# A change to a kernel

A Trainium2 kernel in raw Bass. Each change is traced through the code before it is run; then its result is given, and at the end why.

## The inputs

From the reference program:

~~~python
kernel_name = 'mk_recurrent_d2_jaxref_r8_1ae5a8'
~~~

The reference program's inputs, by name, type and shape:

~~~text
L0_attn_x: float32 [4, 1024, 256]
L0_attn_wq: float32 [256, 256]
L0_attn_wk: float32 [256, 256]
L0_attn_wv: float32 [256, 256]
L0_attn_wo: float32 [256, 256]
L0_ffn_w1: float32 [704, 256]
L0_ffn_w2: float32 [704, 256]
L0_ffn_w3: float32 [256, 704]
L1_attn_W_attn: float32 [256, 768]
L1_attn_b_attn: float32 [768]
L1_attn_W_proj: float32 [256, 256]
L1_attn_b_proj: float32 [256]
L1_ffn_w_gate: float32 [256, 1024]
L1_ffn_w_up: float32 [256, 1024]
L1_ffn_w_down: float32 [1024, 256]
~~~

## The kernel

This version passes the check below. Parts that the changes do not touch are left out, as marked.

~~~python
from contextlib import ExitStack
import concourse.bass as bass
from concourse import mybir
F32 = mybir.dt.float32
F32R = mybir.dt.float32r
BF16 = mybir.dt.bfloat16
ALU = mybir.AluOpType
ACT = mybir.ActivationFunctionType
AX = mybir.AxisListType
P = 128
BANK = 512
B, T, D = 4, 1024, 256
HEADS, DH = 16, 16
KI = D // P
TILES = T // P
HG = 4
GROUPS = HEADS // HG
# ... lines 18 to 23 left out
SPLITS = 96
# ... lines 25 to 32 left out
BASE = 512
# ... lines 34 to 37 left out
class SplitWeights:
    def __init__(self, nc, name, matrices):
# ... lines 40 to 45 left out
        self.high_done = nc.alloc_semaphore(f"{name}_high_done")
        self.low_done = nc.alloc_semaphore(f"{name}_low_done")
    def load(self, sp):
        for (dram, _, _, at, w), s in zip(self.pieces, self.loaded):
            sp.dma_start(self.raw[:, at:at + w], dram).then_inc(s, 16)
    def scalar(self, act):
        for (_, high, _, at, w), s in zip(self.pieces, self.loaded):
            act.wait_ge(s, 16)
            self.nc.scalar.activation(high, self.raw[:, at:at + w], ACT.Copy).then_inc(self.high_done, 1)
# ... lines 55 to 60 left out
    def vector(self, dve, i):
        _, high, low, at, w = self.pieces[i]
        dve.wait_ge(self.high_done, i + 1)
        self.nc.vector.tensor_tensor(low, self.raw[:, at:at + w], high.bitcast(F32),
                                     ALU.subtract).then_inc(self.low_done, 1)
    def ready(self, engine):
        engine.wait_ge(self.low_done, len(self.pieces))
class TernaryWeights:
# ... lines 69 to 87 left out
    def load(self, sp):
        raw = self.areas()[0]
        for (dram, _, at, w), s in zip(self.pieces, self.loaded):
            sp.dma_start(raw[:, at:at + w], dram).then_inc(s, 16)
# ... lines 92 to 120 left out
    def vector(self, dve, i):
        raw, second, _, _, above, below = self.areas()
        _, out, at, w = self.pieces[i]
        cols = slice(at, at + w)
        self.nc.vector.tensor_scalar(second[:, cols], raw[:, cols], below[:, i:i + 1], None,
                                     ALU.is_lt).then_inc(self.below_done, 1)
        dve.wait_ge(self.below_done, i + 1)
        self.nc.vector.scalar_tensor_tensor(out, raw[:, cols], above[:, i:i + 1], second[:, cols],
                                            ALU.is_gt, ALU.subtract).then_inc(self.parts_done, 1)
    def ready(self, engine):
        engine.wait_ge(self.parts_done, self.n)
def layer_norm(nc, dve, k, section, sems, bufs):
    x_loaded, bn_done, stats_done, rstd_done, xn_done, stood_alone, turned = sems
    x_in, xn, bn, mv, var_eps, rstd = bufs
    if section == 0:
        dve.wait_ge(x_loaded, BASE + (k + 1) * 16)
    if section < 2:
        for i in (2 * section, 2 * section + 1):
            nc.vector.bn_stats(bn[:, i], x_in[:, i]).then_inc(bn_done, 1)
# ... lines 140 to 149 left out
    if section >= 2:
        for i in (2 * section - 4, 2 * section - 3):
            ins = nc.vector.tensor_scalar(xn[:, i], x_in[:, i], mv[:, i, 0:1], rstd[:, i:i + 1],
                                          ALU.subtract, ALU.mult)
        if section == 3:
            ins.then_inc(xn_done, 1)
def ffn_pass(nc, known, layer, x_dram, g_dram, weights, w_up_parts, w_down_parts, consts):
# ... lines 157 to 159 left out
    BT = BANK // P
# ... lines 161 to 163 left out
    with ExitStack() as ctx:
# ... lines 165 to 170 left out
        x_in = sb("x_in", [P, BT, D], F32)
# ... lines 172 to 176 left out
        minus_half = sb("minus_half", [P, BT], F32)
        xT = [sb(f"xT{i}", [P, 2, KI, BANK], F32R) for i in range(2)]
        act_gate = sb("act_gate", [P, 2, BANK], F32)
        hid = sb("hid", [P, 2, NCH, BANK], F32)
        hT = [sb(f"hT{i}", [P, 2, NCH, BANK], F32R) for i in range(2)]
        sig = sb("sig", [P, 2, BANK], F32)
        g_out = sb("g_out", [P, BT, D], F32)
        if sparse:
            mag = sb("mag", [P, NCH, BANK], F32)
            beats = sb("beats", [P, 6, BANK], BF16)
            votes = sb("votes", [P, 4, BANK], BF16)
            half_votes = sb("half_votes", [P, 4, BANK], BF16)
        ps_up = ctx.enter_context(nc.psum_tensor(f"f{layer}_ps_up", [P, 4, BANK], F32))
        ps_xT = ctx.enter_context(nc.psum_tensor(f"f{layer}_ps_xT", [P, KI, BANK], F32))
        ps_down = ctx.enter_context(nc.psum_tensor(f"f{layer}_ps_down", [P, 2, BANK], F32))
        weights.raw = sb("raw", [P, weights.columns], F32)[:]
        weights.total = ps_down[:, 0]
        x_loaded, bn_done, stats_done, rstd_done, xn_done = (
            sem("x_loaded"), sem("bn_done"), sem("stats_done"), sem("rstd_done"), sem("xn_done"))
        half_set, stood_alone = sem("half_set"), sem("stood_alone")
        turned, xT_high, xT_ready = sem("turned"), sem("xT_high"), sem("xT_ready")
        gate_full, up_full, gate_taken, hid_done = sem("gate_full"), sem("up_full"), sem("gate_taken"), sem("hid_done")
        mag_done, beats_done, votes_done, kept = sem("mag_done"), sem("beats_done"), sem("votes_done"), sem("kept")
        high_done, low_done = sem("high_done"), sem("low_done")
        down_done, sig_done, g_done, g_stored = sem("down_done"), sem("sig_done"), sem("g_done"), sem("g_stored")
        block = ctx.enter_context(nc.Block())
        ident = consts[:, C_IDENT:C_IDENT + P]
        def n_par(half, m):
            return (half * NCH + m) % 2
        x_v = x_dram.rearrange("(k i p) d -> k p i d", i=BT, p=P)
        g_v = g_dram.rearrange("(k i p) d -> k p i d", i=BT, p=P)
        def rows(v, k):
            return v[bass.ds(k, 1)].rearrange("o p i d -> p (o i) d")
        def over_blocks(engine, periods):
            periods(0, 0, "first")
            with engine.Fori(0, BLOCKS // 2 - 1) as i:
                periods(i * 2 + 1, 1, "body")
                periods(i * 2 + 2, 0, "body")
# ... lines 215 to 220 stand in the diff
                sp.wait_ge(xn_done, BASE + k)
                sp.dma_start(x_in[:], rows(x_v, k)).then_inc(x_loaded, 16)
# ... lines 223 to 230 stand in the diff
                body(k)
                store(k - 3)
            store(BLOCKS - 3)
            store(BLOCKS - 2)
            store(BLOCKS - 1)
            sp.wait_ge(g_stored, BASE + 16 * BLOCKS)
        @block.gpsimd
        def _(pool):
            nc.gpsimd.memset(minus_half[:], -0.5).then_inc(half_set, 1)
            pool.wait_ge(half_set, BASE + 1)
            def inverse_deviation(k):
                pool.wait_ge(stats_done, BASE + k * 5 + 5)
                nc.gpsimd.tensor_tensor(rstd[:], var_eps[:], minus_half[:], ALU.pow).then_inc(rstd_done, 1)
            def low_parts(k, half):
                for m in range(NCH):
                    n = k * 2 * NCH + half * NCH + m
                    w = MEMB[half * NCH + m]
                    pool.wait_ge(high_done, BASE + n + 1)
                    nc.gpsimd.tensor_tensor(hT[1][0:w, half, m], hid[0:w, half, m], hT[0][0:w, half, m].bitcast(F32),
                                            ALU.subtract).then_inc(low_done, 1)
            def periods(k, odd, kind):
                if kind != "last":
                    inverse_deviation(k + 1)
                if kind != "first":
                    low_parts(k - 1, 1)
                low_parts(k, 0)
            inverse_deviation(0)
            over_blocks(pool, periods)
            low_parts(BLOCKS - 1, 1)
        @block.scalar
        def _(act):
            def take_xT(k, odd):
                for ki in range(KI):
                    act.wait_ge(turned, BASE + k * KI + ki + 1)
                    if ki == 0:
                        act.wait_ge(up_full, BASE + (k - 1) * 2 * NCH)
                    nc.scalar.activation(xT[0][:, odd, ki], ps_xT[:, ki], ACT.Copy).then_inc(xT_high, 1)
            def chunk_gate(k, half, m):
# ... lines 269 to 281 left out
            def high_part(k, half, m):
# ... lines 283 to 287 left out
                nc.scalar.activation(hT[0][0:w, half, m], hid[0:w, half, m], ACT.Copy).then_inc(high_done, 1)
# ... lines 289 to 316 left out
            weights.scalar(act)
# ... lines 318 to 322 left out
        ln_sems = (x_loaded, bn_done, stats_done, rstd_done, xn_done, stood_alone, turned)
        ln_bufs = (x_in, xn, bn, mv, var_eps, rstd)
        @block.vector
        def _(dve):
            def low_xT(k, odd):
                for ki in range(KI):
                    dve.wait_ge(xT_high, BASE + k * KI + ki + 1)
                    nc.vector.tensor_tensor(xT[1][:, odd, ki], ps_xT[:, ki], xT[0][:, odd, ki].bitcast(F32),
                                            ALU.subtract).then_inc(xT_ready, 1)
            def hidden(k, half, m):
# ... lines 333 to 336 left out
                dve.wait_ge(low_done, BASE + (k * 2 + half - 2) * NCH + m + 1)
                nc.vector.tensor_tensor(hid[0:w, half, m], ps_up[0:w, 2 * n_par(half, m) + 1],
                                        act_gate[0:w, n_par(half, m)], ALU.mult).then_inc(hid_done, 1)
            def two_of_four(k, half, section):
# ... lines 341 to 348 left out
                if section == 1:
                    dve.wait_ge(beats_done, BASE + q * 6 + 6)
                    first = [(0, 1, ALU.add), (3, 0, ALU.subtract), (5, 1, ALU.subtract), (2, 4, ALU.add)]
                    for c, (i, j, op) in enumerate(first):
                        nc.vector.tensor_tensor(half_votes[:, c], beats[:, i], beats[:, j], op).then_inc(votes_done, 1)
                if section == 2:
                    second = [(2, ALU.add), (4, ALU.add), (3, ALU.subtract), (5, ALU.add)]
# ... lines 356 to 386 left out
            weights.ones(dve)
            for m in range(4):
                layer_norm(nc, dve, 0, m, ln_sems, ln_bufs)
            weights.vector_begin(dve)
            low_xT(0, 0)
            for i in range(len(weights.pieces)):
                weights.vector(dve, i)
# ... lines 394 to 400 left out
        def _(pe):
# ... lines 402 to 423 left out
            def down(k, half):
                q = k * 2 + half
                pe.wait_ge(low_done, BASE + (q + 1) * NCH)
# ... lines 427 to 447 left out
            weights.tensor(pe)
            turn(0)
            weights.ready(pe)
# ... lines 451 to 453 left out
SLOTS = 48
LEAD = 18
LN_WORK = {(0, 19): ("aggregate", 0, 0), (1, 4): ("aggregate", 1, 0)}
# ... lines 457 to 474 left out
PART_SLOTS = ((23, 27, 31, 35), (17, 21, 25, 29))
# ... lines 476 to 484 left out
def paced():
# ... lines 486 to 490 left out
    load = [tile_width(tile) + 64 for tile in range(SLOTS)]
    scale = sum(load) / sum(map(sum, shares))
    beside, tile, done, share = [], 0, 0, 0
    for own, v_own in shares:
        here = []
        for upto in (share + own + v_own / 2, share + own + v_own):
            here.append([])
            while tile < SLOTS and done + load[(tile + LEAD) % SLOTS] / 2 <= upto * scale:
                done += load[(tile + LEAD) % SLOTS]
# ... lines 500 to 534 left out
PER = len(order_of("body"))
def attention_pass(nc, known, layer, x_dram, g_dram, out_dram, stack_dram, weights, w_parts, w_out_parts, gammas, consts,
# ... lines 537 to 539 left out
    HT = TILES // 2
# ... lines 541 to 543 left out
    with ExitStack() as ctx:
# ... lines 545 to 552 left out
        x_in = sb("x_in", [P, HT, D], F32)
# ... lines 554 to 559 left out
        qk = sb("qk", [P, 2, BANK], F32)
        rest = sb("rest", [P, 2, BANK], F32)
        parts = sb("parts", [P, 2, 3, T], BF16)
        q_stack = sb("q_stack", [P, HEADS, T], BF16)
        k_stack = sb("k_stack", [P, HEADS, T], BF16)
        v = sb("v", [P, TILES, HEADS, VW], F32)
# ... lines 566 to 578 left out
        x_old = sb("x_old", [P, 4, D], F32)
# ... lines 580 to 585 left out
        weights.raw = probs[:].rearrange("p n w -> p (n w)")[:, 0:weights.columns]
        weights.total = ps_exp[:, 0]
        x_loaded, bn_done, stats_done, rstd_done, xn_done = (
            sem("x_loaded"), sem("bn_done"), sem("stats_done"), sem("rstd_done"), sem("xn_done"))
        x_1_loaded = sem("x_1_loaded")
        const_set, dve_set, stood_alone = sem("const_set"), sem("dve_set"), sem("stood_alone")
        small_full = sem("small_full")
        xT_high, xT_ready = sem("xT_high"), sem("xT_ready")
        qk_ready, high_done, rest_done, mid_done, low_done = (
            sem("qk_ready"), sem("high_done"), sem("rest_done"), sem("mid_done"), sem("low_done"))
# ... lines 596 to 602 left out
        pv_turned, inverted, pair_done, turned_back = sem("pv_turned"), sem("inverted"), sem("pair_done"), sem("turned_back")
        attn_high, attn_ready = sem("attn_high"), sem("attn_ready")
        ends_loaded = [sem("ends_loaded_even"), sem("ends_loaded_odd")]
        out_stored = [sem("out_stored_even"), sem("out_stored_odd")]
        s_done, gated, x_added = sem("s_done"), sem("gated"), sem("x_added")
        block = ctx.enter_context(nc.Block())
        ident = consts[:, C_IDENT:C_IDENT + P]
        x_half = x_dram.rearrange("(k i p) d -> k p i d", i=HT, p=P)
        x_pair = x_dram.rearrange("(k i p) d -> k p i d", i=2, p=P)
        g_pair = g_dram.rearrange("(k i p) d -> k p i d", i=2, p=P)
        out_pair = out_dram.rearrange("(k i p) d -> k p i d", i=2, p=P)
        def rows(view, k):
            return view[bass.ds(k, 1)].rearrange("o p i d -> p (o i) d")
        def pair_of(buf, i):
            return buf[:, 2 * (i % 2):2 * (i % 2) + 2]
        def flat(ap):
            return ap.rearrange("p i d -> p (i d)")
        order = {"before": BEFORE, "first": order_of("first"), "body": order_of("body"),
                 "last": order_of("last"), "behind": OUTS}
        def small_count(kind, it, key):
            n = order[kind].index(key) + 1
            if kind == "before":
                return n
            n = n + len(BEFORE)
            if kind == "first":
                return n
            n = n + len(order["first"])
            if kind == "behind":
                return n + (B - 2) * PER + len(order["last"])
            return n + (it - 1) * PER
        def small_bank(kind, item):
            return (ps_pv if kind == "before" and BEFORE.index(item) % 2 else ps_small)[:, 0]
        def group_no(b, g):
            return b * GROUPS + g
        def step_no(b, g, s):
            return group_no(b, g) * len(STEPS) + s
        def width(t, j):
            start = max(j * P, t * BANK)
# ... lines 641 to 651 stand in the diff
            def store_parts(b, c):
                sp.wait_ge(low_done, BASE + (b * KI + c) * 4 + 4)
                sp.wait_ge(stack_loaded[c], BASE + b * 192)
                sp.dma_start(stack_dram[c].rearrange("q w p t -> p q w t"), parts[:]).then_inc(parts_stored, 16)
            def load_stack(b, c):
                sp.wait_ge(parts_stored, BASE + (b * KI + c + 1) * 16)
                sp.wait_ge(pv_done, BASE + step_no(b - 1, 2 * c + 1, len(STEPS) - 1) + 1)
                for s in range(SPLITS // DH):
                    for dst, w, which in ((q_stack, 0, Q_PARTS[s]), (k_stack, 1, K_PARTS[s])):
                        sp.dma_start(dst[s * DH:(s + 1) * DH, c * HC:(c + 1) * HC, :],
                                     stack_dram[c, w, which].rearrange("(h d) t -> d h t", d=DH)).then_inc(stack_loaded[c], 16)
            def load_max(b, g):
                if g == 0:
                    sp.wait_ge(const_set, BASE + CONSTS_SET)
                sp.wait_ge(maxT_ready, BASE + group_no(b, g) + 1)
                for h in range(HG):
                    sp.dma_start(q_stack[MAX_AT:P, g * HG + h, :],
                                 maxT[h * MAXROWS:(h + 1) * MAXROWS, :]).then_inc(maxT_loaded, 16)
            def load_ends(b, i):
                sp.wait_ge(out_stored[i % 2], BASE + (b * 2 + i // 2) * 16)
                sp.dma_start(pair_of(x_old, i), rows(x_pair, b * 4 + i)).then_inc(ends_loaded[i % 2], 16)
                sp.dma_start(pair_of(g_in, i), rows(g_pair, b * 4 + i)).then_inc(ends_loaded[i % 2], 16)
            def store_ends(b, i):
                sp.wait_ge(x_added, BASE + b * 4 + i + 1)
                sp.dma_start(rows(out_pair, b * 4 + i), pair_of(x_old, i)).then_inc(out_stored[i % 2], 16)
            def sequence(b, kind):
                more = kind != "last"
                if more:
                    load_x(b + 1, 0)
                if kind != "first":
                    load_stack(b, 1)
                    store_ends(b - 1, 2)
                    store_ends(b - 1, 3)
                else:
                    sp.wait_ge(xT_ready, BASE + 2 * KI)
                load_ends(b, 0)
                load_ends(b, 1)
                if more:
                    load_x(b + 1, 1)
                load_max(b, 1)
                if more:
                    store_parts(b + 1, 0)
                load_max(b, 2)
                if more:
                    load_stack(b + 1, 0)
                    store_parts(b + 1, 1)
                load_max(b, 3)
                store_ends(b, 0)
                if more:
                    load_max(b + 1, 0)
# ... lines 702 to 709 stand in the diff
            load_max(0, 0)
            sequence(0, "first")
            with sp.Fori(1, B - 1) as b:
                sequence(b, "body")
            sequence(B - 1, "last")
            store_ends(B - 1, 2)
# ... lines 716 to 721 stand in the diff
            pool.wait_ge(const_set, BASE + 1)
# ... lines 723 to 741 stand in the diff
                pool.wait_ge(exp_done, BASE + step_no(b, g, s) * HG + HG)
                pool.sem_inc(stood_alone, 1)
                block_ = probs[:, at:at + HG, 0:P]
                nc.gpsimd.affine_select(block_, block_, [[0, HG], [1, P]], ALU.is_ge, zero, base=0,
                                        channel_multiplier=-1).then_inc(masked, 1)
            def split_max(b, g):
                gn = group_no(b, g)
                pool.wait_ge(max_step, BASE + gn * 4 + 1)
                pool.wait_ge(maxT_ready, BASE + gn)
                pool.sem_inc(stood_alone, 1)
                top = max_parts[:].rearrange("p i h w -> p h i w")
                nc.gpsimd.tensor_copy(top[:, :, :, 0], max_tmp[:, 0]).then_inc(max_step, 1)
                pool.wait_ge(max_step, BASE + gn * 4 + 2)
                nc.gpsimd.tensor_tensor(max_tmp[:, 1], max_tmp[:, 0], top[:, :, :, 0], ALU.subtract).then_inc(max_step, 1)
                pool.wait_ge(max_step, BASE + gn * 4 + 3)
                pool.sem_inc(stood_alone, 1)
                nc.gpsimd.tensor_copy(top[:, :, :, 1], max_tmp[:, 1]).then_inc(max_step, 1)
                pool.wait_ge(max_step, BASE + gn * 4 + 4)
                nc.gpsimd.tensor_tensor(top[:, :, :, 2], max_tmp[:, 1], top[:, :, :, 1], ALU.subtract).then_inc(max_split, 1)
            def normalise(b, g, t):
                no = group_no(b, g) * 2 + t
                pool.wait_ge(inverted, BASE + no + 1)
                pool.wait_ge(turned_back, BASE + (b * KI + g // 2) * 2 + t - 1)
                nc.gpsimd.tensor_tensor(pair[:, t, :, g % 2], turned[:, :, 0:DH],
                                        inverse[:].unsqueeze(2).broadcast_to([P, BLKS, DH]),
                                        ALU.mult).then_inc(pair_done, 1)
            def low_attention(b, c, t):
                no = (b * KI + c) * 2 + t
                pool.wait_ge(attn_high, BASE + no + 1)
                cols = slice(t * BANK, (t + 1) * BANK)
                nc.gpsimd.tensor_tensor(attn[1][:, c, cols], attn_raw[:], attn[0][:, c, cols].bitcast(F32),
                                        ALU.subtract).then_inc(attn_ready, 1)
            def add(b, i):
                no = b * 4 + i
                pool.wait_ge(ends_loaded[i % 2], BASE + (b * 2 + i // 2 + 1) * 32)
                pool.wait_ge(s_done, BASE + no + 1)
                gate, new = flat(pair_of(g_in, i)), flat(pair_of(x_old, i))
                nc.gpsimd.tensor_tensor(gate, s_scaled[:, i % 2], gate, ALU.mult).then_inc(gated, 1)
                pool.wait_ge(gated, BASE + no + 1)
                nc.gpsimd.tensor_tensor(new, gate, new, ALU.add).then_inc(x_added, 1)
            def sequence(b, kind):
                at, last = small_work(kind), kind == "last"
                for g in range(GROUPS):
                    bg, gg = (b, g - 1) if g else (b - 1, GROUPS - 1)
                    for n in range(SLOTS):
                        item = at[g].get(n, ("",))
                        if not last and LN_WORK.get((g, n), ("",))[0] == "aggregate":
                            inverse_deviation(b + 1, LN_WORK[g, n][1])
                        if n == TURN_SLOT:
                            normalise(b, g, 0)
                        if n == TURN_SLOT - BEHIND and (g or kind != "first"):
# ... lines 793 to 801 stand in the diff
                            low_attention(bg, gg // 2, 1)
                        if n == SPLIT_MAX_SLOT and not (last and g == GROUPS - 1):
                            split_max(b + (g + 1) // GROUPS, (g + 1) % GROUPS)
                        if item[0] == "o":
                            add(owner(item, b), item[1])
                        if n % HG == HG - 1 and n // HG in DIAGONAL:
                            mask(b, g, n // HG)
            nc.gpsimd.memset(q_stack[SPLITS:P].bitcast(F32), 0.0).then_inc(const_set, 1)
            pool.wait_ge(const_set, BASE + 2)
            inverse_deviation(0, 0)
            inverse_deviation(0, 1)
# ... lines 813 to 823 stand in the diff
                sequence(b, "body")
            sequence(B - 1, "last")
            normalise(B - 1, GROUPS - 1, 1)
            low_attention(B - 1, 1, 1)
            for _, i in OUTS:
                add(B - 1, i)
        @block.scalar
        def _(act):
            def take_xT(sec, it, b, u, ki):
                act.wait_ge(small_full, BASE + small_count(sec, it, ("x", u, ki)))
                nc.scalar.activation(xT[0][:, ki, u * BANK:(u + 1) * BANK], small_bank(sec, ("x", u, ki)),
                                     ACT.Copy).then_inc(xT_high, 1)
            def take_qk(sec, it, b, what, c, u):
                n = (2 if what == "k" else 0) + u
                no = (b * KI + c) * 4 + n
                act.wait_ge(small_full, BASE + small_count(sec, it, (what, c, u)))
                act.wait_ge(rest_done, BASE + no - 1)
                scale, bias = 1.0, 0.0
                if what == "q":
                    scale = s_qscale if layer == 0 else DH ** -0.5
                if biased:
                    at = (S_QB if what == "q" else S_KB) + c
                    bias = small[:, at:at + 1]
                src = small_bank(sec, (what, c, u))
                nc.scalar.activation(qk[:, n % 2], src, ACT.Identity, scale=scale, bias=bias).then_inc(qk_ready, 1)
                w, cols = n // 2, slice((n % 2) * BANK, (n % 2 + 1) * BANK)
                act.wait_ge(parts_stored, BASE + (b * KI + c) * 16)
                act.wait_ge(qk_ready, BASE + no + 1)
                nc.scalar.activation(parts[:, w, 0, cols], src, ACT.Identity, scale=scale,
                                     bias=bias).then_inc(high_done, 1)
            def middle_part(b, c, n):
                no = (b * KI + c) * 4 + n
                w, cols = n // 2, slice((n % 2) * BANK, (n % 2 + 1) * BANK)
                act.wait_ge(rest_done, BASE + no + 1)
                nc.scalar.activation(parts[:, w, 1, cols], rest[:, n % 2], ACT.Copy).then_inc(mid_done, 1)
            def take_v(sec, it, b, c, u):
                act.wait_ge(small_full, BASE + small_count(sec, it, ("v", c, u)))
                act.wait_ge(pv_done, BASE + step_no(b - 1, 2 * c + 1, len(STEPS) - 1) + 1)
                act.wait_ge(const_set, BASE + CONSTS_SET)
# ... lines 863 to 874 left out
            def exponential(b, g, n):
                s, h = n // HG, n % HG
                no = step_no(b, g, s) * HG + h
                _, w = width(*STEPS[s])
                act.wait_ge(exp_full, BASE + no + 1)
                act.wait_ge(pv_done, BASE + step_no(b, g, s) + 1 - RP // HG)
                nc.scalar.activation(probs[:, n % RP, 0:w], ps_exp[:, n % NE, 0:w], ACT.Exp).then_inc(exp_done, 1)
            def sequence(b, kind):
                at, last = small_work(kind), kind == "last"
                for g in range(GROUPS):
                    for n in range(SLOTS):
# ... lines 886 to 888 left out
                        if g in (1, 2) and n in PART_SLOTS[g - 1] and not last:
                            middle_part(b + 1, g - 1, PART_SLOTS[g - 1].index(n))
# ... lines 891 to 897 left out
            def small_item(sec, it, key, b):
# ... lines 899 to 901 left out
                elif kind in "qk":
# ... lines 903 to 907 left out
            weights.scalar(act)
            for key in BEFORE:
                small_item("before", 0, key, 0)
                if key[0] in "qk":
                    middle_part(0, key[1], (2 if key[0] == "k" else 0) + key[2])
            sequence(0, "first")
            with act.Fori(1, B - 1) as b:
                sequence(b, "body")
# ... lines 916 to 918 left out
        def _(dve):
            nc.vector.memset(mask_add[:, 0:BANK - P], 0.0).then_inc(dve_set, 1)
            nc.vector.tensor_copy(mask_add[:, BANK - P:BANK], consts[:, C_MAXMASK:C_MAXMASK + P]).then_inc(dve_set, 1)
            nc.vector.tensor_copy(ident_b[:], ident).then_inc(dve_set, 1)
            nc.vector.memset(max_in[:], LOWEST).then_inc(dve_set, 1)
            dve.wait_ge(dve_set, BASE + 4)
            weights.ones(dve)
            def statistics(b, u, i, x_half=x_in, loaded=None):
                if i == 0:
                    dve.wait_ge(*(loaded or (x_loaded, BASE + (b * 2 + u) * 16)))
                nc.vector.bn_stats(bn[:, i], x_half[:, i]).then_inc(bn_done, 1)
            def aggregate(b, u):
                no = b * 2 + u
                dve.wait_ge(bn_done, BASE + no * 4 + 4)
# ... lines 933 to 935 left out
                dve.wait_ge(stats_done, BASE + no * 5 + 4)
                nc.vector.tensor_scalar(var_eps[:], mv[:, :, 1], EPS_LN, None, ALU.add).then_inc(stats_done, 1)
            def norm(b, u, i, x_half=x_in):
                if i == 0:
                    dve.wait_ge(rstd_done, BASE + b * 2 + u + 1)
                ins = nc.vector.tensor_scalar(x_half[:, i], x_half[:, i], mv[:, i, 0:1], rstd[:, i:i + 1],
                                              ALU.subtract, ALU.mult)
                if i == HT - 1:
                    ins.then_inc(xn_done, 1)
            def low_xT(sec, it, b, u, ki):
                no = (b * 2 + u) * KI + ki
                dve.wait_ge(xT_high, BASE + no + 1)
                cols = slice(u * BANK, (u + 1) * BANK)
                nc.vector.tensor_tensor(xT[1][:, ki, cols], small_bank(sec, ("x", u, ki)), xT[0][:, ki, cols].bitcast(F32),
                                        ALU.subtract).then_inc(xT_ready, 1)
# ... lines 951 to 959 left out
            def maximum(b, g, tile):
                no = group_no(b, g) * SLOTS + tile
# ... lines 962 to 965 left out
                dve.wait_ge(max_full, BASE + no + 1)
# ... lines 967 to 982 left out
            def turn(b, g, t):
                no = group_no(b, g) * 2 + t
                dve.wait_ge(pv_done, BASE + step_no(b, g, 3 if t == 0 else 11) + 1)
                dve.wait_ge(pair_done, BASE + no)
                nc.vector.transpose(turned[:].rearrange("p k c -> p (k c)"), ps_pv[:, 0]).then_inc(pv_turned, 1)
                dve.wait_ge(pv_turned, BASE + no + 1)
# ... lines 989 to 993 left out
            def scale_out(sec, it, b, i):
                no = b * 4 + i
                dve.wait_ge(small_full, BASE + small_count(sec, it, ("o", i)))
                dve.wait_ge(gated, BASE + no - 1)
# ... lines 998 to 1012 left out
                elif kind == "o":
                    scale_out(sec, it, b, key[1])
            def sequence(b, kind):
                at, last = small_work(kind), kind == "last"
                for g in range(GROUPS):
                    bg, gg = (b, g - 1) if g else (b - 1, GROUPS - 1)
                    for n in range(SLOTS):
                        if n in at[g]:
                            small_item(kind, b, at[g][n], owner(at[g][n], b))
                        if not last and (g, n) in LN_WORK:
                            what, u, i = LN_WORK[g, n]
                            if what == "statistics":
                                statistics(b + 1, u, i)
                            elif what == "aggregate":
                                aggregate(b + 1, u)
                            else:
                                norm(b + 1, u, i)
                        if n == TURN_SLOT:
                            turn(b, g, 0)
                        if n == BACK_SLOT and g % 2:
                            turn_back(b, g // 2, 0)
                        if n == TURN_SLOT - BEHIND and (g or kind != "first"):
                            turn(bg, gg, 1)
                        if n == BACK_SLOT - BEHIND and (g == 2 or (g == 0 and kind != "first")):
                            turn_back(bg, gg // 2, 1)
                        for ahead, mg, tile in lead_tiles(g, n, 0) + lead_tiles(g, n, 1):
                            if last and ahead:
                                continue
                            maximum(b + ahead, mg, tile)
                            if tile == SLOTS - 1:
                                negate_max(b + ahead, mg)
            for u, x_half in enumerate((x_in, x_old)):
                for i in range(HT):
                    statistics(0, u, i, x_half, ((x_loaded, x_1_loaded)[u], BASE + 16))
                aggregate(0, u)
                for i in range(HT):
                    norm(0, u, i, x_half)
            weights.vector_begin(dve)
            for n, (_, u, ki) in enumerate(NORM):
# ... lines 1052 to 1058 stand in the diff
                maximum(0, 0, tile)
            negate_max(0, 0)
            for tile in range(LEAD):
                maximum(0, 1, tile)
            sequence(0, "first")
            with dve.Fori(1, B - 1) as b:
                sequence(b, "body")
            sequence(B - 1, "last")
            turn(B - 1, GROUPS - 1, 1)
            turn_back(B - 1, 1, 1)
            for _, i in OUTS:
                scale_out("behind", B - 1, B - 1, i)
        @block.tensor
        def _(pe):
            def taken(item, b):
                kind = item[0]
                if kind == "x":
                    return xT_ready, (b * 2 + item[1]) * KI + item[2] + 1
                if kind in "qk":
                    return high_done, (b * KI + item[1]) * 4 + (2 if kind == "k" else 0) + item[2] + 1
                if kind == "v":
                    return v_ready, (b * KI + item[1]) * 2 + item[2] + 1
                if kind == "m":
                    return maxT_ready, group_no(b, item[1]) + 1
                return s_done, b * 4 + item[1] + 1
            def project(out, b, what, c, u):
                pe.wait_ge(xT_ready, BASE + (b + 1) * 2 * KI)
                for ki in range(KI):
                    for n, (wp, xp) in enumerate(passes):
                        ins = nc.tensor.matmul(out, w_parts[wp][:, "qk".index(what), ki, c * P:(c + 1) * P],
                                               xT[xp][:, ki, u * BANK:(u + 1) * BANK],
                                               start=(ki == 0 and n == 0), stop=(ki == KI - 1 and n == len(passes) - 1))
                ins.then_inc(small_full, 1)
            def values(out, c, u):
                for i in range(HT):
                    tile = slice((u * HT + i) * P, (u * HT + i + 1) * P)
                    for ki in range(KI):
                        for n, (wp, xp) in enumerate(passes):
                            ins = nc.tensor.matmul(out[:, i * P:(i + 1) * P], xT[xp][:, ki, tile],
# ... lines 1098 to 1101 left out
            def turn_x(out, b, u, ki, x_half=x_in):
                pe.wait_ge(xn_done, BASE + b * 2 + u + 1)
                for i in range(HT):
                    ins = nc.tensor.transpose(out[:, i * P:(i + 1) * P], x_half[:, i, ki * P:(ki + 1) * P], ident)
# ... lines 1106 to 1113 left out
            def project_out(out, b, i):
                pe.wait_ge(attn_ready, BASE + (b * KI + KI - 1) * 2 + i // 2 + 1)
                for j in range(2):
                    tile = slice((2 * i + j) * P, (2 * i + j + 1) * P)
# ... lines 1118 to 1123 left out
            def small_item(item, b, before, section="body"):
# ... lines 1125 to 1129 left out
                if kind == "x":
                    turn_x(out, b, item[1], item[2], x_old if item[1] and section == "before" else x_in)
                elif kind in "qk":
# ... lines 1133 to 1139 left out
            def max_tile(b, g, tile):
                no = group_no(b, g) * SLOTS + tile
# ... lines 1142 to 1146 left out
                pe.wait_ge(max_taken, BASE + no - NM + 1)
                nc.tensor.matmul(ps_max[:, tile % NM, 0:w], q_stack[0:MAX_AT, head, i * P:(i + 1) * P],
                                 k_stack[0:MAX_AT, head, piece * BANK:piece * BANK + w],
                                 start=True, stop=True).then_inc(max_full, 1)
            def scores(b, g, n):
# ... lines 1152 to 1155 left out
                no = step_no(b, g, s) * HG + h
                if n == 0:
                    pe.wait_ge(maxT_loaded, BASE + (group_no(b, g) + 1) * 64)
                pe.wait_ge(exp_done, BASE + no - NE + 1)
                nc.tensor.matmul(ps_exp[:, n % NE, 0:w], k_stack[:, head, j * P:(j + 1) * P],
                                 q_stack[:, head, q0:q0 + w], start=True, stop=True).then_inc(exp_full, 1)
            def weigh(b, g, s):
# ... lines 1163 to 1165 left out
                if s in DIAGONAL:
                    pe.wait_ge(masked, BASE + group_no(b, g) * len(DIAGONAL) + DIAGONAL.index(s) + 1)
                else:
                    pe.wait_ge(exp_done, BASE + step_no(b, g, s) * HG + HG)
                if first:
                    pe.wait_ge(pv_turned, BASE + group_no(b, g) * 2 + t)
                    if t == 0:
                        pe.wait_ge(v_ready, BASE + (b * KI + g // 2 + 1) * 2)
                for h in range(HG):
                    ins = nc.tensor.matmul(ps_pv[h * VW:(h + 1) * VW, 0, q0 - t * BANK:q0 - t * BANK + w],
                                           v[:, j, g * HG + h], probs[:, (s * HG + h) % RP, 0:w],
                                           start=first, stop=last)
                ins.then_inc(pv_done, 1)
            def sequence(b, kind):
                at, last = small_work(kind), kind == "last"
                before = [(("m", 0), b)]
                for g in range(GROUPS):
                    for n in range(SLOTS):
                        if n in at[g]:
                            item = at[g][n]
                            small_item(item, owner(item, b), before)
                            before = [(item, owner(item, b))]
                        scores(b, g, n)
                        for part in range(2):
                            if part and weighed_at(n) is not None:
                                s = weighed_at(n)
                                if s >= 0:
                                    weigh(b, g, s)
                                elif g:
                                    weigh(b, g - 1, len(STEPS) + s)
                                elif kind != "first":
                                    weigh(b - 1, GROUPS - 1, len(STEPS) + s)
                            for ahead, mg, tile in lead_tiles(g, n, part):
                                if not (last and ahead):
                                    max_tile(b + ahead, mg, tile)
            pe.wait_ge(dve_set, BASE + 4)
            weights.tensor(pe)
            for n, item in enumerate(BEFORE[:-1]):
                if n == len(NORM):
# ... lines 1205 to 1211 stand in the diff
            for tile in range(LEAD):
                max_tile(0, 1, tile)
            sequence(0, "first")
            with pe.Fori(1, B - 1) as b:
                sequence(b, "body")
            sequence(B - 1, "last")
            for n in range(WEIGH_LAG // HG, -1, -1):
                weigh(B - 1, GROUPS - 1, len(STEPS) - 1 - n)
            before = [(("o", 1), B - 1)]
            for item in OUTS:
                small_item(item, B - 1, before)
                before = [(item, B - 1)]
def build(nc, x, consts_dram, small_dram, a0_w, a0_wo, f0_up, f0_down, a1_w, a1_wo, f1_up, f1_down, out):
    known = {}
    g_dram = nc.dram_tensor("gate", [B * T, D], F32).ap()
    x1_dram = nc.dram_tensor("x_after_layer_0", [B * T, D], F32).ap()
    stack_dram = nc.dram_tensor("qk_parts", [KI, 2, 3, P, T], BF16).ap()
    with ExitStack() as ctx:
        consts = ctx.enter_context(nc.sbuf_tensor("consts", [P, C_END], F32))
        small = ctx.enter_context(nc.sbuf_tensor("small", [P, S_END], F32))
        gammas = ctx.enter_context(nc.sbuf_tensor("gammas", [P, 9], F32))
        with ExitStack() as c0:
            loaded = nc.alloc_semaphore("consts_loaded")
            bias_scaled = nc.alloc_semaphore("bias_scaled")
            block = c0.enter_context(nc.Block())
            @block.sync
            def _(sp):
                sp.dma_start(consts[:], consts_dram).then_inc(loaded, 16)
                sp.dma_start(small[:], small_dram).then_inc(loaded, 16)
            @block.vector
            def _(dve):
                dve.wait_ge(loaded, 32)
                q_bias = small[:, S_QB:S_QB + KI]
                nc.vector.tensor_scalar(q_bias, q_bias, DH ** -0.5, None, ALU.mult).then_inc(bias_scaled, 1)
                dve.wait_ge(bias_scaled, 1)
        with ExitStack() as c0:
            up = c0.enter_context(nc.sbuf_tensor("f0_up", [P, 2, KI, 6, P], F32R))
            down = c0.enter_context(nc.sbuf_tensor("f0_down", [P, 6, D], F32R))
# ... lines 1250 to 1252 left out
            weights = TernaryWeights(nc, "f0w", [(f0_up[:, 0:wide], wide, flat_up[:, 0]),
# ... lines 1254 to 1256 left out
            ffn_pass(nc, known, 0, x, g_dram, weights, [up], [down], consts)
        with ExitStack() as c0:
# ... lines 1259 to 1262 left out
            weights = TernaryWeights(nc, "a0w", [(a0_w[:, i * wide:(i + 1) * wide], wide, flat_w[:, i]) for i in range(3)]
                                     + [(a0_wo, wide, wo[:].rearrange("p c d -> p (c d)"))],
                                     1e-5, 0.0, D * D, gammas, 0, scaled=True)
            attention_pass(nc, known, 0, x, g_dram, x1_dram, stack_dram, weights, [w], [wo], gammas, consts, small,
# ... lines 1267 to 1272 left out
        with ExitStack() as c0:
# ... lines 1274 to 1277 left out
            weights = SplitWeights(nc, "f1w", [(f1_up, 2 * KI * 8 * P, *flat_up), (f1_down, 8 * D, *flat_down)])
            ffn_pass(nc, known, 1, x1_dram, g_dram, weights, up, down, consts)
        with ExitStack() as c0:
# ... lines 1281 to 1284 left out
            weights = SplitWeights(nc, "a1w", [(a1_w, 3 * KI * D, *flat_w), (a1_wo, KI * D, *flat_wo)])
            attention_pass(nc, known, 1, x1_dram, g_dram, out, stack_dram, weights, w, wo, gammas, consts, small, None)
def laid_out(inputs):
# ... lines 1288 to 1313 left out
    def rows(a):
        return np.ascontiguousarray(a.reshape(P, -1))
    return {
        "x": f["L0_attn_x"].reshape(B * T, D), "consts": consts, "small": small,
        "a0_w": rows(thirds([f[f"L0_attn_w{n}"].T for n in "qkv"])), "a0_wo": rows(out_rows(f["L0_attn_wo"].T)),
        "f0_up": rows(f0), "f0_down": rows(f0d),
        "a1_w": rows(thirds([wa[:, i * D:(i + 1) * D] for i in range(3)])), "a1_wo": rows(out_rows(f["L1_attn_W_proj"])),
        "f1_up": rows(f1), "f1_down": rows(f1d),
# ... lines 1322 to 1337 left out
~~~

## The check

Each version is built for the chip and then run in the instruction-level simulator with its race detector on. The run must end, and the outputs must be finite and agree with the reference within bounds. A version can fail by a data race, a semaphore race, a deadlock, NaN or inf, wrong values, a read of memory that it has not written, or a refusal by the build. The simulator fills memory that was never written with NaN and refuses most reads of bytes that still belong to an earlier tile.

## Change 1, to the kernel above

~~~diff
--- before.py
+++ after.py
@@ -215,6 +215,8 @@
             periods(BLOCKS - 1, 1, "last")
         @block.sync
         def _(sp):
+            sp.dma_start(x_in[:], rows(x_v, 0)).then_inc(x_loaded, 16)
+            weights.load(sp)
             for s in counts:
                 sp.sem_inc(s, BASE)
             def body(k):
@@ -223,8 +225,6 @@
             def store(k):
                 sp.wait_ge(g_done, BASE + k * 2 + 2)
                 sp.dma_start(rows(g_v, k), g_out[:]).then_inc(g_stored, 16)
-            body(0)
-            weights.load(sp)
             body(1)
             body(2)
             with sp.Fori(3, BLOCKS) as k:
@@ -641,11 +641,11 @@
             return start, (t + 1) * BANK - start
         @block.sync
         def _(sp):
+            sp.dma_start(x_in[:], rows(x_half, 0)).then_inc(x_loaded, 16)
+            sp.dma_start(x_old[:], rows(x_half, 1)).then_inc(x_1_loaded, 16)
+            weights.load(sp)
             for s in counts:
                 sp.sem_inc(s, BASE)
-            def load_first_x():
-                sp.dma_start(x_in[:], rows(x_half, 0)).then_inc(x_loaded, 16)
-                sp.dma_start(x_old[:], rows(x_half, 1)).then_inc(x_1_loaded, 16)
             def load_x(b, u):
                 sp.wait_ge(xT_ready, BASE + (b * 2 + u) * KI)
                 sp.dma_start(x_in[:], rows(x_half, b * 2 + u)).then_inc(x_loaded, 16)
@@ -702,8 +702,6 @@
                 store_ends(b, 1)
                 load_ends(b, 2)
                 load_ends(b, 3)
-            load_first_x()
-            weights.load(sp)
             for c in range(KI):
                 store_parts(0, c)
                 load_stack(0, c)
@@ -716,6 +714,18 @@
             store_ends(B - 1, 3)
             sp.wait_ge(out_stored[0], BASE + B * 32)
             sp.wait_ge(out_stored[1], BASE + B * 32)
+        def rest_of(engine, b, c, n):
+            no = (b * KI + c) * 4 + n
+            w, cols = n // 2, slice((n % 2) * BANK, (n % 2 + 1) * BANK)
+            engine.wait_ge(high_done, BASE + no + 1)
+            engine.wait_ge(low_done, BASE + no - 1)
+            engine.tensor_tensor(rest[:, n % 2], qk[:, n % 2], parts[:, w, 0, cols], ALU.subtract).then_inc(rest_done, 1)
+        def low_part(engine, b, c, n):
+            no = (b * KI + c) * 4 + n
+            w, cols = n // 2, slice((n % 2) * BANK, (n % 2 + 1) * BANK)
+            engine.wait_ge(mid_done, BASE + no + 1)
+            engine.tensor_tensor(parts[:, w, 2, cols], rest[:, n % 2], parts[:, w, 1, cols],
+                                 ALU.subtract).then_inc(low_done, 1)
         @block.gpsimd
         def _(pool):
             nc.gpsimd.memset(minus_half[:], -0.5).then_inc(const_set, 1)
@@ -723,19 +733,6 @@
             def inverse_deviation(b, u):
                 pool.wait_ge(stats_done, BASE + (b * 2 + u) * 5 + 5)
                 nc.gpsimd.tensor_tensor(rstd[:], var_eps[:], minus_half[:], ALU.pow).then_inc(rstd_done, 1)
-            def rest_of(b, c, n):
-                no = (b * KI + c) * 4 + n
-                w, cols = n // 2, slice((n % 2) * BANK, (n % 2 + 1) * BANK)
-                pool.wait_ge(high_done, BASE + no + 1)
-                pool.wait_ge(low_done, BASE + no - 1)
-                nc.gpsimd.tensor_tensor(rest[:, n % 2], qk[:, n % 2], parts[:, w, 0, cols],
-                                        ALU.subtract).then_inc(rest_done, 1)
-            def low_part(b, c, n):
-                no = (b * KI + c) * 4 + n
-                w, cols = n // 2, slice((n % 2) * BANK, (n % 2 + 1) * BANK)
-                pool.wait_ge(mid_done, BASE + no + 1)
-                nc.gpsimd.tensor_tensor(parts[:, w, 2, cols], rest[:, n % 2], parts[:, w, 1, cols],
-                                        ALU.subtract).then_inc(low_done, 1)
             zero = pool.to_reg(0.0)
             def mask(b, g, s):
                 at = s * HG % RP
@@ -793,9 +790,9 @@
                             normalise(bg, gg, 1)
                         if item[0] in ("q", "k"):
                             what, c, u = item
-                            rest_of(b + 1, c, (2 if what == "k" else 0) + u)
+                            rest_of(pool, b + 1, c, (2 if what == "k" else 0) + u)
                         if g in (1, 2) and n in PART_SLOTS[g - 1] and not last:
-                            low_part(b + 1, g - 1, PART_SLOTS[g - 1].index(n))
+                            low_part(pool, b + 1, g - 1, PART_SLOTS[g - 1].index(n))
                         if n == HIGH_SLOT and g % 2:
                             low_attention(b, g // 2, 0)
                         if n == HIGH_SLOT - BEHIND and (g == 2 or (g == 0 and kind != "first")):
@@ -813,11 +810,8 @@
             nc.gpsimd.memset(v[:], 1.0).then_inc(const_set, 1)
             pool.wait_ge(rstd_done, BASE + 2)
             pool.wait_ge(const_set, BASE + 3)
-            nc.gpsimd.memset(k_stack[SPLITS:P, :HEADS // 2], 1.0).then_inc(const_set, 1)
+            nc.gpsimd.memset(k_stack[SPLITS:P], 1.0).then_inc(const_set, 1)
             pool.wait_ge(const_set, BASE + 4)
-            for n in range(2 * 4):
-                rest_of(0, n // 4, n % 4)
-                low_part(0, n // 4, n % 4)
             split_max(0, 0)
             sequence(0, "first")
             with pool.Fori(1, B - 1) as b:
@@ -1052,7 +1046,10 @@
                 low_xT("before", 0, 0, u, ki)
                 if n < len(weights.pieces):
                     weights.vector(dve, n)
-            nc.vector.memset(k_stack[SPLITS:P, HEADS // 2:], 1.0).then_inc(dve_set, 1)
+            for n in range(2 * 4):
+                rest_of(dve, 0, n // 4, n % 4)
+                low_part(dve, 0, n // 4, n % 4)
+            dve.wait_ge(const_set, BASE + 3)
             for key in VALUES[0]:
                 small_item("before", 0, key, 0)
             for tile in range(SLOTS):
@@ -1205,7 +1202,6 @@
                     weights.ready(pe)
                 small_item(item, 0, [(BEFORE[n - 2], 0)] if n >= 2 else [], "before")
             pe.wait_ge(const_set, BASE + CONSTS_SET)
-            pe.wait_ge(dve_set, BASE + 5)
             for tile in range(SLOTS):
                 max_tile(0, 0, tile)
             small_item(BEFORE[-1], 0, [(BEFORE[-3], 0)], "before")
~~~

### Trace

1. Hunks in order.
- FFN sync, top: `x_in` load (`x_loaded` +16) and `weights.load(sp)` move ahead of `sp.sem_inc(s, BASE)`.
- FFN sync, lower: `body(0)` and the old `weights.load` go.
- Attention sync: `x_in`, `x_old` and weight loads (`x_loaded`, `x_1_loaded`, the weights' `loaded`) move ahead of the `sem_inc` loop; `load_first_x` goes.
- `rest_of`, `low_part` become shared helpers with an `engine` argument: `rest`, `qk`, `parts`, `high_done`, `low_done`, `rest_done`, `mid_done`.
- GpSimd body calls pass `pool`.
- GpSimd start: `k_stack[SPLITS:P]` is filled whole; the eight first-batch `rest_of`/`low_part` pairs go.
- Vector start: its half `k_stack` memset goes; the eight pairs and a wait on `const_set` arrive.
- TensorE: `pe.wait_ge(dve_set, BASE + 5)` goes.

2. FFN load without `body(0)`. The removed block held `sp.wait_ge(xn_done, BASE + k)` with k=0, a wait on 512. Only the SP's own `sem_inc` is needed for 512, since no normalisation has happened, so it guarded no reader. `x_in` has no earlier reader in this pass, and the pass sits in its own `nc.Block()` after the previous one. `body(1)` then waits on `xn_done` 513, which needs block 0 normalised.

3. Can the DMA's increment and the SP's +512 on `x_loaded` meet a wait wrongly? The Vector waits `x_loaded, BASE + (k + 1) * 16`, for k=0 value 528. Before `body(1)` issues, the available increments are 16 and 512, total 528. Either alone gives at most 512, so the wait needs both, in any arrival order. `body(1)` sits behind `xn_done` 513, itself behind 528. The middle trip k=3 needs 576 and the loads remain chained through `xn_done`. The printed kernel also has GpSimd doing `memset(minus_half[:], -0.5).then_inc(const_set, 1)` at once, concurrently with SP's base increments, so the scheme already leaves the order of base and first count open. The value argument is what closes it here.

4. The attention loads: statistics wait `((x_loaded, x_1_loaded)[u], BASE + 16)`. Each semaphore gets one DMA of 16 and, if it is in `counts`, 512; the construction of `counts` is left out and unchanged. `load_x(1, 0)` waits `xT_ready, BASE + 4`, after both halves were normalised and transposed, so the next 16 reach `x_loaded` only then; `statistics(1, 0, ...)` wants BASE+32, met exactly by the second load.

5. Do the weight loads need the base? `act.wait_ge(s, 16)` uses `loaded` without BASE, so no. They write `weights.raw`, which in attention is a view of `probs`; the first write of `probs` outside the weights' own processing comes from `exponential`, after weight processing on the ScalarE. `x1_dram` for layer 1 is finished by `sp.wait_ge(out_stored[...], BASE + B * 32)` in layer 0.

6. The shared helpers. `engine.tensor_tensor` with `pool` or `dve`: the block argument already serves `pool.to_reg`, `sp.dma_start`, so it is the engine. Names `rest`, `qk`, `parts` and the semaphores are bound before the definition in the same function. Operands are SBUF, all starting at partition 0: fp32 minus bf16 to fp32, then fp32 minus bf16 to bf16. They are legal on VectorE, with no PSUM involved. The Trainium skill's VectorE page warns that a same-engine read after write needs a semaphore; `low_part` reads `rest` behind `mid_done`, which ScalarE raises after `rest_done`.

7. First trips on the Vector. n=0: `rest_of` waits `high_done` 513, `low_done` 511. ScalarE's `take_qk` raised `high_done` to 513 after waiting `rest_done` 511. `rest_done` becomes 513; `middle_part` waits 513 and raises `mid_done` to 513; `low_part` waits 513 and raises `low_done` to 513. n=2: `rest_of` needs `low_done` 513, the n=0 part, whose reads of `rest[:, 0]` are thus over, and its `mid_done` wait covered ScalarE's read. n=4: ScalarE waits `parts_stored` 528, from `store_parts(0, 0)`, which wants `low_done` 516, reached after n=3. n=7: `low_done` 520 releases `store_parts(0, 1)`.

8. Does the hand-over to GpSimd leave increments unordered? The first body call has no=8: it waits `high_done` 521 and `low_done` 519. The second alone would miss the Vector's eighth `low_done`. But `high_done` 521 comes after `act.wait_ge(parts_stored, BASE + 32)`, which needs `store_parts(0, 1)`, which needs `low_done` 520. So all sixteen Vector increments precede GpSimd's first.

9. Deadlock from the Vector's new position? Old order: norm items, values, maxima. New: norm items, eight pairs, values, maxima. All `weights.vector` calls precede the pairs: up to four fit the norm trips, as `low_xT` visits two halves times two `ki`, and pieces number four or three. So `weights.ready` on TensorE can pass. TensorE waits for `BEFORE[n - 2]` to be taken: "x" on `xT_ready`, done; "q"/"k" on `high_done`, ScalarE. A value item taken by the Vector and standing before the last "q"/"k" item would stall TensorE, and with it the Vector's pair. The order inside `BEFORE` and the Vector's value code are left out, so this stays possible but unshown. With values behind projections, the values wait on nothing from the maxima.

10. The new `dve.wait_ge(const_set, BASE + 3)`. `const_set` counts `minus_half` 1, `q_stack` 2, `v` 3, `k_stack` 4. The third needs no later Vector work; GpSimd reaches it after the two `inverse_deviation` calls, fed by `aggregate(0, u)`, earlier on the Vector. It can be met, and orders any Vector write of `v` behind the ones.

11. `k_stack` rows 96 to 127 for heads 8 to 15: formerly the Vector's with `dve_set` 517. Now the fourth `const_set` increment covers all sixteen heads. TensorE still waits `BASE + CONSTS_SET` before `max_tile`; the constant is left out, but the printed memsets give four increments, numbered by their own waits, and `load_max` uses the same constant. Other printed `dve_set` waits ask for 4, which four increments still supply. `load_stack` writes rows 0 to 95 only, disjoint.

12. Does GpSimd lose an order that it had from the removed pairs? `split_max(0, 0)` waits on `max_step` and `maxT_ready` itself. Its `sequence` items wait on their own counts. Nothing printed relied on the pairs.

13. Weighing. No certain fault appears. The riskiest new access is the Vector's write of `rest` and `parts` shared later with GpSimd, closed by `act.wait_ge(parts_stored, BASE + (b * KI + c) * 16)` feeding `high_done`. The residual risk is a stall from the unseen order of `BEFORE`, ahead of a complaint about early increments on `x_loaded`. The forecast is a pass.

Verdict before the run: it passes the check (chance of passing: 77 in 100).

### Result

The version passed the check.

## Why change 1 passed

A near version failed with a data race:

~~~text
RaceCondition: Single-core race (core 0)
WRITE(a1_v) without proper synchronization with prior op WRITE(a1_v) which is Pool instruction #473, but this WRITE is only synchronized with Pool instructions through #472.
Prior Instruction I-16265 :  PL Memset out=[dt.float32@a1_v_set:[[4096, 128], [1, 4096]]] mode=Const constant=1065353216  update:S[att_const_set]++1
Current Instruction I-20245 : DVE TensorTensor wait:S[att_pv_done]>=488 out=[dt.float32@a1_v_set:[[4096, 128], [32, 8], [1, 16]]] in=[dt.float32@a1_ps_small_set:[[512, 128], [1, 128]], dt.float32@small_set+4:[[516, 128], [1, 128]]] op=AluOpType.add 
~~~

From that version to this one:

~~~diff
--- before.py
+++ after.py
@@ -1050,4 +1050,5 @@
                 rest_of(dve, 0, n // 4, n % 4)
                 low_part(dve, 0, n // 4, n % 4)
+            dve.wait_ge(const_set, BASE + 3)
             for key in VALUES[0]:
                 small_item("before", 0, key, 0)
~~~

The place that could most easily break is the Vector's first write of `v`. GpSimd fills all of `v` with ones by `nc.gpsimd.memset(v[:], 1.0).then_inc(const_set, 1)`, its third `const_set` increment, and the Vector then writes the sum of a `ps_small` slice and a `small` slice into parts of those bytes. The rule, from the message and the checker: two writes of the same bytes on different engines need a semaphore order.

The removed GpSimd pairs stood after `pool.wait_ge(const_set, BASE + 3)`. With them on GpSimd, later `high_done` and transfer steps could only follow once the memset was done, so they likely carried an order to the Vector. With the pairs on the Vector that path is gone.

The line that replaces it is `dve.wait_ge(const_set, BASE + 3)`, ahead of `for key in VALUES[0]`. The near version differs by this line alone. Its message names the pair: Pool `Memset` on `a1_v_set`, constant 1065353216 (the bits of 1.0), updating `att_const_set`, and a `DVE TensorTensor` add into the same tensor. The Vector was synchronised "only synchronized with Pool instructions through #472", one short of #473, the memset.

On a chip. No chip run of this version is shown, and a pass in the simulator leaves that open.

The trace in hindsight. The forecast was right. Step 10 decided it: it numbers the `const_set` increments and says the wait orders "any Vector write of `v` behind the ones". Step 12 is false where it says "Nothing printed relied on the pairs": the near version's message shows that, with the pairs gone and no added wait, the Vector's write of `v` was unordered with GpSimd's memset. Step 13 ranked `rest` and `parts` as the riskiest access; the message shows it was `v`. Step 9 left the order inside `BEFORE` open, on left-out lines; the run ended, so that doubt is settled for this version. Step 4's `counts` and step 11's `CONSTS_SET` also rested on left-out lines.

To carry over. When work is moved off an engine, list what the waits and increments in that work ordered by the way, such as an initial memset before another engine's first write of the same buffer, and find the wait that now does it.
